# A change to a kernel

A Trainium2 kernel in raw Bass. Each change is traced through the code before it is run; then its result is given, and at the end why.

## The inputs

From the reference program:

~~~python
kernel_name = 'mk_flamingo_gated_d1_seqx_r8_b3ad37'
~~~

The reference program's inputs, by name, type and shape:

~~~text
x: float32 [4, 256, 256]
ctx_1024: float32 [4, 256, 128]
g_xattn: float32 [1]
g_ffn: float32 [1]
L0_xattn_in_proj_w: float32 [256, 128]
L0_xattn_conv_w: float32 [256, 4]
L0_xattn_conv_b: float32 [256]
L0_xattn_x_proj_w: float32 [40, 256]
L0_xattn_dt_proj_w: float32 [256, 8]
L0_xattn_dt_proj_b: float32 [256]
L0_xattn_A_log: float32 [256, 16]
L0_xattn_D: float32 [256]
L0_ffn_gate_w: float32 [8, 256]
L0_ffn_shared_wg: float32 [352, 256]
L0_ffn_shared_wu: float32 [352, 256]
L0_ffn_shared_wd: float32 [256, 352]
L0_ffn_exp_wg: float32 [8, 176, 256]
L0_ffn_exp_wu: float32 [8, 176, 256]
L0_ffn_exp_wd: float32 [8, 256, 176]
~~~

## The kernel

This version passes the check below. Parts that the changes do not touch are left out, as marked.

~~~python
from contextlib import ExitStack
import numpy as np
import concourse.bass as bass
from concourse import mybir
F32 = mybir.dt.float32
BF16 = mybir.dt.bfloat16
F32R = mybir.dt.float32r
U32 = mybir.dt.uint32
ALU = mybir.AluOpType
ACT = mybir.ActivationFunctionType
P = 128
B, L, D = 4, 256, 256
DM, DI, DS, DC, DR = 128, 256, 16, 4, 8
EH = DI // P
LH = L // P
KT = D // P
NE, FF = 8, 176
NU = NE + 2
FCAT = NU * FF
FB = (FCAT + P - 1) // P
LASTF = FCAT - (FB - 1) * P
SCALE = 2.5
EPS = 1e-5
PC_CONVW = 0
PC_CONVB = PC_CONVW + EH * DC
PC_DTB = PC_CONVB + EH
PC_D = PC_DTB + EH
PC_ALOG = PC_D + EH
PC_GX = PC_ALOG + EH * DS
PC_GF = PC_GX + 1
NPC = PC_GF + 1
XROWS = 3 * 2 * DS
XM = XROWS + DR
WARM = (6, 20, 1, 6)
PE_STATES = 8
DA_RING, DBU_RING, PROD_RING, HT_RING = 2, 3, 3, 4
STEPS = B * DS
NS = LH
HALF = DS // NS
W = NS * EH * P
TILES = B * LH
UNITS = B * LH * NU
NSPLIT = NU // 2
GROUPS = [(0, 4), (4, 8), (8, 12), (12, FB)]
NG = len(GROUPS)
def group_last_unit(g):
    return (min(GROUPS[g][1] * P, FCAT) - 1) // FF
def part_end(p):
    return (p + 1) * HALF
def step_range(m):
    b, n = divmod(m, DS)
    half, k = divmod(n, HALF)
    return b, NS * k, half * P, (half + 1) * P
AT = {"spread_c": 0.669, "keep_ends": 0.9, "scan": 0.39, "prod": 1.713}
BEFORE = {"project": 3.496, "project_out": 4.382, "tap0": 4.519, "tap1": 5.199, "tap2": 7.081, "tanh_u": 7.435,
          "silu_u": 7.735, "xproj": 7.802, "xproj_out": 8.529, "split0": 8.98, "split1": 9.2, "split2": 9.4, "dt": 9.6, "dt_out": 10.243, "soft_exp": 10.6,
          "log_1": 11.02, "soft_log": 11.2, "log_2": 11.6, "delta0": 12.485, "delta1": 13.151, "delta2": 13.574}
SHIFT = (0, 0.019, -0.078, -0.07)
BEHIND = {"skip": -0.408, "y_sum": 1.5, "gate_y": 1.726, "to_tokens": 2.226, "residual": 2.843, "stats": 3.129, "variance": 3.347,
          "norm": 3.7, "to_features": 4.27, "to_features_out": 4.937, "features_hi": 4.947, "features_lo": 4.989,
          "logits": 4.994, "logits_out": 5.188, "route": 5.4}
CHAIN_FROM = 1.3
CHAIN = (1.003, 1.144, 0.937, 1.145, 0.93, 1.152, 1.157, 1.225)
GATE = {"z_stats": 1.097, "z_norm": 4.198, "z_gate": 5.1}
WEIGHTS_FROM, WEIGHTS_EVERY = 4, 1.5
UNIT = {"up": 0, "gate": 0.026, "mul": 0.302, "hidden": 0.321}
SHARED_FROM, ROUTED_FROM = 5, -0.3
UNITS_PER_STEP = (1.149, 1.248, 1.248, 1.252, 1.248, 1.234, 1.199, 0.916)
def unit_times():
    at = []
    for unit in range(UNITS):
        t, j = divmod(unit, NU)
        time = part_end(t) + CHAIN_FROM + (SHARED_FROM - CHAIN_FROM if j < 2 else ROUTED_FROM - CHAIN_FROM) * CHAIN[t]
        if at:
            time = max(time, at[-1] + 1 / UNITS_PER_STEP[t])
        at.append(time)
    return at
def groups_after(unit, lag):
    u0 = unit - lag
    if u0 < 0 or u0 >= UNITS:
        return []
    t, j = divmod(u0, NU)
    return [NG * t + g for g in range(NG) if group_last_unit(g) == j]
DOWN_TIME = 1.9
HOLDS = {"project": ("M", "tap2"), "xproj": ("M", "split2"), "dt": ("M", "log_2"), "y_sum": ("D", "gate_y"),
         "to_tokens": ("D", "residual"), "to_features": ("D", "to_features_out"), "logits": ("D", "route"),
         "down": ("D", "finish")}
def one_at_a_time(times):
    order, held = [], {"M": None, "D": ("gate_y", 0)}
    streams = ({task: "before" for task in BEFORE} | {task: "behind" for task in BEHIND}
               | {task: "units" for task in UNIT} | {"down": "down", "finish": "down"})
    waiting = {stream: [] for stream in ("before", "behind", "units", "down")}
    def holds(task, i):
        if task == "up":
            return ("M", "hidden") if groups_after(i, 2) else None
        return None if (task, i) == ("y_sum", 0) else HOLDS.get(task)
    def place(task, i):
        order.append((task, i))
        for bank in held:
            if held[bank] == (task, i):
                held[bank] = None
        if holds(task, i):
            bank, until = holds(task, i)
            held[bank] = (until, i)
    def may(task, i):
        return not holds(task, i) or held[holds(task, i)[0]] is None
    for time, task, i in times:
        if task in streams:
            waiting[streams[task]].append((task, i))
        else:
            place(task, i)
        moved = True
        while moved:
            moved = False
            for queue in waiting.values():
                while queue and may(*queue[0]):
                    place(*queue.pop(0))
                    moved = True
    assert not any(waiting.values())
    return order
def schedule():
    times = [(m + AT[task], task, m) for m in range(STEPS) for task in ("spread_c", "scan", "prod")]
    times += [(m + AT["keep_ends"], "keep_ends", m) for m in range(STEPS) if m % DS < HALF]
    times += [(DS * (b - 1) + at + SHIFT[b], task, b) for b in range(1, B) for task, at in BEFORE.items()]
    times += [(DS * b + at, task, b) for b in range(B) for task, at in GATE.items()]
    times += [(part_end(p) + CHAIN_FROM + (at - CHAIN_FROM) * CHAIN[p], task, p) for p in range(TILES)
              for task, at in BEHIND.items()]
    times += [(WEIGHTS_FROM + WEIGHTS_EVERY * k + late, task, k) for k in range(NSPLIT)
              for late, task in ((0.0, "weights_hi"), (0.6, "weights_lo"))]
    at = unit_times()
    for unit in range(UNITS):
        times += [(at[unit] + UNIT[task], task, unit) for task in ("up", "hidden")]
        after = at[min(unit + 1, UNITS - 1)] + (unit + 1 == UNITS)
        times += [(after + UNIT[task], task, unit) for task in ("gate", "mul")]
    for t in range(TILES - 1):
        ready = at[min(NU * t + NU + 2, UNITS - 1)]
        times += [(ready - 0.001, "down", t), (ready + DOWN_TIME, "finish", t)]
    prologue = [(task, 0) for task in (
        "load", "project", "project_out", "tap0", "tap1", "tap2", "tanh_u", "silu_u", "xproj", "xproj_out", "split0",
        "dt", "split1", "split2", "dt_out", "soft_exp", "log_1", "soft_log", "log_2")]
    prologue += [("spread_b", 0), ("spread_b", 1)]
    prologue += [(task, 0) for task in ("delta0", "delta1", "delta2", "first")]
    return prologue + one_at_a_time(sorted(times)) + [("flush", UNITS), ("finish", TILES - 1)]
def mixer(nc, ctxT, x, params, w_in, w_x, w_dt, w_gate, w_up, w_down, ident_in, sel_in, out):
    order = schedule()
    with ExitStack() as stack:
        def sb(name, shape, dt=F32):
            return stack.enter_context(nc.sbuf_tensor(name, shape, dt))
        def ps(name, shape, dt=F32):
            return stack.enter_context(nc.psum_tensor(name, shape, dt))
        def sem(name):
            return stack.enter_context(nc.semaphore(name))
# ... lines 153 to 157 left out
        wdt = sb("wdt", [P, DI])
        wg = sb("wg", [P, KT, NE])
        wup = sb("wup", [P, NU - NSPLIT, KT, 2 * FF])
        whi = sb("whi", [P, NSPLIT, KT, 2 * FF], F32R)
        wlo = sb("wlo", [P, NSPLIT, KT, 2 * FF], F32R)
        wdn = sb("wdn", [P, FB, D])
        ident = sb("ident", [P, P])
        sel = sb("sel", [P, 2 * DS, P], BF16)
        zeros = sb("zeros", [P, 512], BF16)
        cwh = sb("cwh", [P, EH * DC + EH])
        aneg = sb("aneg", [P, EH * DS])
        aexp = sb("aexp", [P, EH * DS])
        gtanh = sb("gtanh", [P, 2])
        gates = sb("gates", [P, 2])
        minus_half = sb("minus_half", [P, B * LH])
        zst = sb("zst", [P, B * LH, 6])
        zmv = sb("zmv", [P, B * LH, 2])
        zve = sb("zve", [P, B * LH])
        zrs = sb("zrs", [P, B * LH])
        zn = sb("zn", [P, LH, L])
        zt = sb("zt", [P, LH, L])
        sz = sb("sz", [P, LH, L])
        xh = sb("xh", [P, EH, L])
        u = sb("u", [P, 2, EH, L])
        xdbl = sb("xdbl", [P, L])
        parts = sb("parts", [XROWS, 2, L], BF16)
        dln = sb("dln", [P, EH, L])
        drel = sb("drel", [P, EH, L])
        dy = sb("dy", [P, EH, L])
        dnc = sb("dnc", [P, EH, L])
        dsum, tu = dnc, drel
        delta = sb("delta", [P, 2, EH, L])
        du = sb("du", [P, 2, EH, L])
        uD = sb("uD", [P, EH, P])
        bb = sb("bb", [P, 2, DS, L])
        dbu = sb("dbu", [P, DBU_RING, W])
        hs = sb("hs", [P, 2, W])
        prod = sb("prod", [P, PROD_RING, W])
        acc = sb("acc", [P, 2, W])
        ends = sb("ends", [P, HALF, NS * EH])
        yg = sb("yg", [P, EH, L])
        x2 = x_sb
        st2 = sb("st2", [P, LH, 6])
        mv2 = sb("mv2", [P, LH, 2])
        ve2 = sb("ve2", [P, LH])
        rs2 = sb("rs2", [P, LH])
        hn = sb("hn", [P, LH, D])
        hnT = sb("hnT", [P, 2, KT, L])
        hnhi = sb("hnhi", [P, 2, KT, P], F32R)
        hnlo = sb("hnlo", [P, 2, KT, P], F32R)
        score = sb("score", [P, 2 * NE])
        rest = sb("rest", [P, 2 * NE])
        top = sb("top", [P, 8])
        den = sb("den", [P, 1])
        rden = sb("rden", [P, 1])
        znb = sb("znb", [P, B * LH])
        znh = sb("znh", [P, B * LH])
        nb2 = sb("nb2", [P, LH])
        wtok = sb("wtok", [P, 2, LH, NE])
        tg = sb("tg", [P, 2, FF])
        ag = sb("ag", [P, 2, FF])
# ... lines 219 to 221 left out
        brows = nc.dram_tensor("brows", (B, DS, L), F32).ap()
        psA = ps("psA", [P, DA_RING, W])
        psC = ps("psC", [P, 2, 512])
        psM = ps("psM", [P, 512])
        psU = ps("psU", [P, 2, 512])
        psD = ps("psD", [P, D])
# ... lines 228 to 238 left out
        s_zst, s_zmv, s_zve, s_zrs, s_zn, s_zt, s_sz = (sem("s_zst"), sem("s_zmv"), sem("s_zve"), sem("s_zrs"),
                                                       sem("s_zn"), sem("s_zt"), sem("s_sz"))
        s_xin, s_xh, s_tap, s_tu, s_u = sem("s_xin"), sem("s_xh"), sem("s_tap"), sem("s_tu"), sem("s_u")
        s_xdbl, s_xd, s_hi, s_rest, s_parts = sem("s_xdbl"), sem("s_xd"), sem("s_hi"), sem("s_rest"), sem("s_parts")
        s_dy = sem("s_dy")
        s_dtp, s_abs, s_dnc, s_del = sem("s_dtp"), sem("s_abs"), sem("s_dnc"), sem("s_del")
        s_delta, s_du, s_uD = sem("s_delta"), sem("s_du"), sem("s_uD")
        s_relu, s_exp, s_ln = sem("s_relu"), sem("s_exp"), sem("s_ln")
# ... lines 247 to 257 left out
        staged = hcat.rearrange("p t c -> p (t c)").rearrange("p (u k f) -> p u k f", u=NSPLIT, k=KT)
        Wh = cwh[:, 0:EH * DC].rearrange("p (h k) -> p h k", h=EH)
        def tile(ap):
            return ap.rearrange("p (s h l) -> p s h l", s=NS, h=EH)
        def soft(b):
            return psM[:, :] if b else psC[:, 1, :]
        def on_pe(m):
            return m < part_end(0)
        def added(m):
            if on_pe(m):
                return s_nsum, m + 1
            part, k = divmod(m - HALF, HALF)
            return s_add, (HALF - 1) * part + max(k, 1)
        def ends_of(m):
            return HALF * (m // DS) + m % HALF + 1
        def finish_delta(engine, task, i):
            if task == "delta0":
                engine.wait_ge(s_dnc, i + 1)
                engine.wait_ge(s_relu, i + 1)
                engine.tensor_tensor(dsum[:, :, :], drel[:, :, :], dnc[:, :, :], ALU.subtract).then_inc(s_del, 1)
            elif task == "delta1":
                engine.wait_ge(s_del, i + 1)
                engine.wait_ge(s_ln, i + 1)
                if i >= 2:
                    engine.wait_ge(s_dA, DS * (i - 1))
                    engine.wait_ge(s_dbu, DS * (i - 1))
                engine.tensor_tensor(delta[:, i % 2], dln[:, :, :], dsum[:, :, :], ALU.add).then_inc(s_delta, 1)
            else:
                engine.wait_ge(s_delta, i + 1)
                engine.wait_ge(s_u, i + 1)
                engine.tensor_tensor(du[:, i % 2], delta[:, i % 2], u[:, i % 2], ALU.mult).then_inc(s_du, 1)
        block = stack.enter_context(nc.Block())
        @block.sync
        def _(sp):
# ... lines 292 to 298 left out
            for b in range(1, B):
                sp.dma_start(x_sb[:, b], x[b].rearrange("(h p) d -> p h d", p=P)).then_inc(d_x, 16)
            for task, i in order:
                if task == "xproj":
                    sp.wait_ge(s_xd, i + 1)
                    sp.dma_start(brows[i], xdbl[0:DS, :]).then_inc(d_brow, 16)
                elif task == "dt":
                    sp.wait_ge(d_brow, 16 * (i + 1))
                    if i == 0:
# ... lines 308 to 329 left out
        def _(pe):
            psM_read, psD_read = [], []
            def take_misc(reader, value):
                if psM_read:
                    pe.wait_ge(*psM_read.pop())
                psM_read.append((reader, value))
            def take_sum(reader, value):
                if psD_read:
                    pe.wait_ge(*psD_read.pop())
                psD_read.append((reader, value))
            def down(g):
                t, q = divmod(g, NG)
                if g == 0:
                    pe.wait_ge(d_wdn, 32)
                if q == 0:
                    take_sum(s_fin, t + 1)
                pe.wait_ge(s_ht, g + 1)
                for f in range(*GROUPS[q]):
                    m = P if f < FB - 1 else LASTF
                    c = (f - GROUPS[q][0]) * P
                    last = pe.matmul(psD[:, :], hT[0:m, g % HT_RING, c:c + P], wdn[0:m, f, :],
                                     start=(f == 0), stop=(f == FB - 1))
                last.then_inc(s_dn, 1)
            def spread_b(k):
                pe.wait_ge(s_parts, 1)
                for i in range(4):
                    last = pe.matmul(psU[:, k, i * P:(i + 1) * P], sel[0:XROWS, 4 * k + i, :], parts[:, 0, 0:P],
                                     start=True, stop=True)
                last.then_inc(s_bps, 1)
            def keep_warm(n):
                for _ in range(n):
                    pe.matmul(psC[:, 0, :], zeros[:, 0:P], zeros[:, :], start=True, stop=True)
            pe.wait_ge(s_blank, 1)
            keep_warm(WARM[0])
            for task, i in order:
                if i == 0 and task in ("xproj", "dt", "spread_b"):
                    keep_warm(WARM[("project", "xproj", "dt", "spread_b").index(task)])
                if task == "project":
                    take_misc(s_tap, EH * (DC - 1) * (i + 1))
                    if i == 0:
                        pe.wait_ge(d_ctx0, 16)
                        pe.wait_ge(d_win, 16)
                    if i == 1:
                        pe.wait_ge(d_ctx, 16)
                    for h in range(EH):
                        last = pe.matmul(psM[:, h * L:(h + 1) * L], win[:, h * P:(h + 1) * P], ctx_sb[:, i, :],
                                         start=True, stop=True)
                    last.then_inc(s_xin, 1)
                elif task == "xproj":
                    take_misc(s_parts, i + 1)
                    if i == 0:
                        pe.wait_ge(d_wx, 16)
                    pe.wait_ge(s_u, i + 1)
                    for h in range(EH):
                        last = pe.matmul(psM[0:XM, 0:L], wx[:, h, :], u[:, i % 2, h, :], start=(h == 0), stop=(h == EH - 1))
                    last.then_inc(s_xdbl, 1)
                elif task == "dt":
                    if i == 0:
                        pe.wait_ge(d_wdt, 16)
                    else:
                        take_misc(s_dnc, i + 1)
                    pe.wait_ge(s_xd, i + 1)
                    for h in range(EH):
                        last = pe.matmul(soft(i)[:, h * L:(h + 1) * L], wdt[XROWS:XM, h * P:(h + 1) * P],
                                         xdbl[XROWS:XM, :], start=True, stop=True)
                    last.then_inc(s_dtp, 1)
                elif task == "spread_b":
                    if i == 0:
                        pe.wait_ge(d_sel, 16)
                    spread_b(i)
                elif task == "spread_c":
# ... lines 401 to 412 left out
                    last.then_inc(s_cps, 1)
                elif task == "prod" and on_pe(i):
                    if i == 0:
                        pe.wait_ge(d_id, 16)
                        take_sum(s_yg, 1)
                    pe.wait_ge(s_prod, i + 1)
                    for j in range(LH):
                        last = pe.matmul(psD[:, :], ident[:, :], prod[:, i % PROD_RING, j * EH * P:(j + 1) * EH * P],
                                         start=(i == 0 and j == 0), stop=False)
                    last.then_inc(s_nsum, 1)
                elif task == "y_sum":
                    half = i % LH
                    if i == 0:
                        pe.wait_ge(s_uD, 1)
                        pe.matmul(psD[:, :], ident[:, :], uD[:, :, :].rearrange("p h l -> p (h l)"),
                                  start=False, stop=True).then_inc(s_ys, 1)
                    else:
                        take_sum(s_yg, i + 1)
                        pe.wait_ge(s_uD, i + 1)
                        pe.matmul(psD[:, :], ident[:, :], uD[:, :, :].rearrange("p h l -> p (h l)"),
                                  start=True, stop=False)
                        pe.wait_ge(*added(part_end(i) - 1))
                        for j in range(NS):
                            last = pe.matmul(psD[:, :], ident[:, :], acc[:, i % 2, j * EH * P:(j + 1) * EH * P],
                                             start=False, stop=(j == NS - 1))
                        last.then_inc(s_ys, 1)
                elif task == "to_tokens":
# ... lines 440 to 464 left out
                if task in ("up", "flush"):
                    for unit in ([i] if task == "up" else range(UNITS, UNITS + 4)):
                        for g in groups_after(unit, 2):
                            t, q = divmod(g, NG)
                            take_misc(s_ht, g + 1)
                            pe.wait_ge(s_mul, unit - 1)
                            for f in range(*GROUPS[q]):
                                m = P if f < FB - 1 else LASTF
                                c = (f - GROUPS[q][0]) * P
                                last = pe.transpose(psM[0:m, c:c + P], hcat[:, t % 2, f * P:f * P + m], ident[:, :])
                            last.then_inc(s_tr, 1)
                        if unit < UNITS:
                            t, j = divmod(unit, NU)
                            b, lh = divmod(t, LH)
                            if unit == 0:
# ... lines 480 to 491 left out
                            else:
# ... lines 493 to 496 left out
                                for k in range(KT):
                                    h_hi, h_lo = hnhi[:, t % 2, k, :], hnlo[:, t % 2, k, :]
                                    w_hi, w_lo = whi[:, j // 2, k, :], wlo[:, j // 2, k, :]
                                    pe.matmul(dst, h_hi, w_hi, start=(k == 0), stop=False)
                                    pe.matmul(dst, h_hi, w_lo, start=False, stop=False)
                                    last = pe.matmul(dst, h_lo, w_hi, start=False, stop=(k == KT - 1))
                            last.then_inc(s_up, 1)
                        for g in groups_after(unit, 3):
                            if g // NG == TILES - 1:
                                down(g)
                elif task == "down":
                    for g in range(NG * i, NG * (i + 1)):
                        down(g)
        @block.scalar
        def _(act):
            act.dma_start(win[:, :], w_in).then_inc(d_win, 16)
            act.dma_start(par[:, :], params).then_inc(d_par, 16)
            def exps(m):
# ... lines 515 to 523 left out
                dst = tile(psA[:, m % DA_RING])
                if m % DS in (0, 1) and m >= DS:
                    act.copy(dst[:, :, :, 0], tile(zeros[:, 0:NS * EH])[:, :, :, 0])
                c = 1 if l0 == 0 else 0
                for j in range(NS):
                    for h in range(EH):
                        last = act.activation(dst[:, j, h, c:], delta[:, b % 2, h, l0 + c:l1], ACT.Exp,
                                              scale=aneg[:, h * DS + s0 + j:h * DS + s0 + j + 1])
                last.then_inc(s_dA, 1)
            def copy_b(k):
                act.wait_ge(s_bps, k + 1)
                act.copy(bb[:, 0, 4 * k:4 * k + 4, 0:P], psU[:, k].rearrange("p (s l) -> p s l", l=P)).then_inc(s_bb, 1)
            for task, i in order:
                if task == "load":
                    act.preload_act_table_set("exp_and_others")
                    act.wait_ge(d_par, 16)
                    act.activation(gtanh[:, :], par[:, PC_GX:PC_GX + 2], ACT.Tanh).then_inc(s_gt, 1)
                    act.activation(aexp[:, :], par[:, PC_ALOG:PC_ALOG + EH * DS], ACT.Exp).then_inc(s_aexp, 1)
                elif task == "project_out":
                    act.wait_ge(s_xin, i + 1)
                    if i == 0:
                        act.wait_ge(s_half, 1)
                    else:
                        act.wait_ge(s_u, i)
                    for h in range(EH):
                        act.activation(xh[:, h, :], psM[:, h * L:(h + 1) * L], ACT.Identity,
                                       scale=Wh[:, h, DC - 1:DC],
                                       bias=cwh[:, EH * DC + h:EH * DC + h + 1]).then_inc(s_xh, 1)
                elif task == "tanh_u":
                    act.wait_ge(s_tap, EH * (DC - 1) * (i + 1))
                    if i >= 1:
                        act.wait_ge(s_del, i)
                    act.activation(tu[:, :, :], xh[:, :, :], ACT.Tanh).then_inc(s_tu, 1)
                    if i == 0:
                        act.preload_act_table_set("natural_log_exp_and_others")
                elif task == "xproj_out":
                    act.wait_ge(s_xdbl, i + 1)
                    if i >= 1:
                        act.wait_ge(s_dtp, i)
                        act.wait_ge(d_brow, 16 * i)
                    act.copy(xdbl[0:XM, :], psM[0:XM, 0:L]).then_inc(s_xd, 1)
                    if i >= 2:
                        act.wait_ge(s_cps, DS * (i - 1))
                    if i == 2:
                        act.wait_ge(s_bps, PE_STATES // 4)
                    act.wait_ge(s_xd, i + 1)
                    act.copy(parts[:, i % 2, :], xdbl[0:XROWS, :]).then_inc(s_hi, 1)
                elif task == "dt_out":
                    act.wait_ge(s_dtp, i + 1)
                    act.wait_ge(s_u, i + 1)
                    for h in range(EH):
                        last = act.activation(drel[:, h, :], soft(i)[:, h * L:(h + 1) * L], ACT.Relu,
                                              bias=par[:, PC_DTB + h:PC_DTB + h + 1])
                    last.then_inc(s_relu, 1)
                    act.wait_ge(s_relu, i + 1)
                    for h in range(EH):
                        last = act.activation(soft(i)[:, h * L:(h + 1) * L], soft(i)[:, h * L:(h + 1) * L], ACT.Abs,
                                              bias=par[:, PC_DTB + h:PC_DTB + h + 1])
                    last.then_inc(s_abs, 1)
                elif task == "soft_exp":
                    if i >= 1:
                        act.preload_act_table_set("natural_log_exp_and_others")
                    act.wait_ge(s_abs, i + 1)
                    act.activation(soft(i), soft(i), ACT.Exp, scale=-1.0).then_inc(s_exp, 1)
                elif task == "soft_log":
                    act.wait_ge(s_dy, i + 1)
                    if i >= 1:
                        act.wait_ge(s_delta, i)
                    act.activation(dln[:, :, :].rearrange("p h l -> p (h l)"), soft(i), ACT.Ln, bias=1.0).then_inc(s_ln, 1)
                elif task == "skip":
                    b, half = divmod(i, LH)
                    act.wait_ge(s_u, b + 1)
                    if i >= 1:
                        act.wait_ge(s_ys, i)
                    for h in range(EH):
                        last = act.activation(uD[:, h, :], u[:, b % 2, h, half * P:(half + 1) * P], ACT.Copy,
                                              scale=par[:, PC_D + h:PC_D + h + 1])
                    last.then_inc(s_uD, 1)
                elif task == "spread_b":
                    copy_b(i)
# ... lines 604 to 622 left out
                elif task == "z_gate":
                    act.wait_ge(s_zn, LH * (i + 1))
                    act.activation(zt[:, :, :], zn[:, :, :], ACT.Tanh, scale=0.5).then_inc(s_zt, 1)
                elif task == "norm":
                    b, h = divmod(i, LH)
# ... lines 628 to 633 left out
                elif task == "to_features_out":
                    b, h = divmod(i, LH)
                    act.wait_ge(s_hT2, i + 1)
                    if b >= 2:
                        act.wait_ge(s_up, LH * NU * (b - 1))
                    c = slice(h * P, (h + 1) * P)
                    act.copy(hnT[:, b % 2, :, c], psB).then_inc(s_hnT, 1)
                elif task == "features_hi":
                    b, h = divmod(i, LH)
                    act.wait_ge(s_hnT, i + 1)
                    if i >= 2:
                        act.wait_ge(s_up, NU * (i - 1))
                    act.copy(hnhi[:, i % 2], hnT[:, b % 2, :, h * P:(h + 1) * P]).then_inc(s_hnhi, 1)
                elif task == "weights_hi":
# ... lines 648 to 653 left out
                elif task == "gate":
                    act.wait_ge(s_up, i + 1)
                    if i >= 2:
                        act.wait_ge(s_ag, i - 1)
                    act.activation(tg[:, i % 2, :], psU[:, i % 2, 0:FF], ACT.Tanh, scale=0.5).then_inc(s_tanh, 1)
                if task in ("hidden", "flush"):
                    for unit in ([i] if task == "hidden" else range(UNITS, UNITS + 4)):
                        for g in groups_after(unit, 2):
                            q = g % NG
# ... lines 663 to 665 left out
                            full = sum(1 for f in range(*GROUPS[q]) if f < FB - 1) * P
                            last = act.copy(hT[:, g % HT_RING, 0:full], psM[:, 0:full])
                            if q == NG - 1:
                                last = act.copy(hT[0:LASTF, g % HT_RING, full:full + P], psM[0:LASTF, full:full + P])
                            last.then_inc(s_ht, 1)
        @block.vector
        def _(dve):
            links = [0]
            def link(ins):
                links[0] += 1
                ins.then_inc(s_chain, 1)
                dve.wait_ge(s_chain, links[0])
            def mul(unit):
                t, j = divmod(unit, NU)
                b, lh = divmod(t, LH)
                if unit == 0:
                    dve.wait_ge(s_wlo, NSPLIT)
                if j == 0 and t >= 2:
                    dve.wait_ge(s_tr, NG * (t - 1))
                dve.wait_ge(s_ag, unit + 1)
# ... lines 686 to 695 left out
            def after_last():
                dve.wait_ge(s_chain, links[0])
            def chained(ins):
                links[0] += 1
                ins.then_inc(s_chain, 1)
            for task, i in order:
                if task == "load":
                    dve.memset(zeros[:, :], 0.0).then_inc(s_blank, 1)
                    dve.memset(psA.rearrange("p r (c l) -> p r c l", l=P)[:, :, :, 0:1], 0.0).then_inc(s_zero, 1)
                    dve.memset(minus_half[:, :], -0.5).then_inc(s_mh, 1)
                    chained(dve.memset(score[:, NE:2 * NE], -1.0))
                    dve.wait_ge(d_par, 16)
                    dve.tensor_scalar(cwh[:, :], par[:, PC_CONVW:PC_DTB], 0.5, None, ALU.mult).then_inc(s_half, 1)
                    dve.wait_ge(s_gt, 1)
                    dve.tensor_scalar(gates[:, :], gtanh[:, :], 0.5, None, ALU.mult).then_inc(s_gates, 1)
                    dve.wait_ge(s_aexp, 1)
                    dve.tensor_scalar(aneg[:, :], aexp[:, :], -1.0, None, ALU.mult).then_inc(s_aneg, 1)
                elif task in ("tap0", "tap1", "tap2"):
                    k = int(task[-1])
                    back = DC - 1 - k
                    dve.wait_ge(s_xh, EH * (i + 1))
                    if i == 0:
                        dve.wait_ge(s_half, 1)
                    for h in range(EH):
                        if k >= 1:
                            dve.wait_ge(s_tap, EH * ((DC - 1) * i + k - 1) + h + 1)
                        dve.scalar_tensor_tensor(xh[:, h, back:L], psM[:, h * L:(h + 1) * L - back],
                                                 Wh[:, h, k:k + 1], xh[:, h, back:L],
                                                 ALU.mult, ALU.add).then_inc(s_tap, 1)
                elif task == "silu_u":
                    dve.wait_ge(s_tu, i + 1)
                    if i >= 2:
                        dve.wait_ge(s_uD, LH * (i - 1))
                        dve.wait_ge(s_du, i - 1)
                    dve.scalar_tensor_tensor(u[:, i % 2], tu[:, :, :], 1.0, xh[:, :, :], ALU.add,
                                             ALU.mult).then_inc(s_u, 1)
                elif task[:-1] == "split":
                    m1, m2 = 2 * 2 * DS, 2 * DS
                    if task == "split0":
                        dve.wait_ge(s_hi, i + 1)
                        dve.tensor_tensor(psM[0:m1, 0:L], psM[0:m1, 0:L], parts[0:m1, i % 2, :], ALU.subtract).then_inc(s_rest, 1)
                    elif task == "split1":
                        dve.wait_ge(s_rest, i + 1)
                        chained(dve.tensor_copy(parts[0:m1, i % 2, :], psM[0:m1, 0:L]))
                    else:
                        after_last()
                        dve.tensor_tensor(parts[0:m2, i % 2, :], psM[0:m2, 0:L], parts[0:m2, i % 2, :],
                                          ALU.subtract).then_inc(s_parts, 1)
                elif task == "log_1":
                    dve.wait_ge(s_exp, i + 1)
                    if i >= 1:
                        dve.wait_ge(s_del, i)
                    dve.tensor_scalar(dy[:, :, :].rearrange("p h l -> p (h l)"), soft(i), 1.0, None,
                                      ALU.add).then_inc(s_dy, 1)
                elif task == "log_2":
                    dve.wait_ge(s_dy, i + 1)
                    dve.wait_ge(s_ln, i + 1)
                    if i >= 1:
                        dve.wait_ge(s_delta, i)
                    dve.scalar_tensor_tensor(dnc[:, :, :].rearrange("p h l -> p (h l)"),
                                             dy[:, :, :].rearrange("p h l -> p (h l)"), -1.0, soft(i), ALU.add,
                                             ALU.subtract).then_inc(s_dnc, 1)
                elif task[:-1] == "delta" and i == 0:
                    finish_delta(dve, task, i)
                elif task == "scan":
# ... lines 761 to 763 left out
                    if i >= 2:
                        dve.wait_ge(s_prod, i - 1)
                    if i >= 2 and (i - 2) % DS < HALF:
                        dve.wait_ge(s_ends, ends_of(i - 2))
                    if l0 == 0:
                        dve.tensor_tensor_scan(hs[:, i % 2], psA[:, i % DA_RING], dbu[:, i % DBU_RING], 0.0,
                                               ALU.mult, ALU.add).then_inc(s_scan, 1)
                    else:
                        dve.wait_ge(s_ends, ends_of(i))
                        for c in range(NS * EH):
                            row = slice(c * P, (c + 1) * P)
                            last = dve.tensor_tensor_scan(hs[:, i % 2, row], psA[:, i % DA_RING, row],
                                                          dbu[:, i % DBU_RING, row], ends[:, i % HALF, c:c + 1],
                                                          ALU.mult, ALU.add)
                        last.then_inc(s_scan, 1)
                elif task == "prod":
# ... lines 780 to 797 left out
                elif task == "z_gate":
                    dve.wait_ge(s_zt, i + 1)
                    dve.scalar_tensor_tensor(sz[:, :, :], zt[:, :, :], 1.0, zn[:, :, :], ALU.add,
                                             ALU.mult).then_inc(s_sz, 1)
                elif task == "gate_y":
                    b, h = divmod(i, LH)
                    l0, l1 = h * P, (h + 1) * P
# ... lines 805 to 810 left out
                elif task == "residual":
# ... lines 812 to 816 left out
                    dve.scalar_tensor_tensor(x2[:, b, h].rearrange("p (k d) -> p k d", k=EH), psB, gates[:, 0:1],
                                             x_sb[:, b, h].rearrange("p (k d) -> p k d", k=EH), ALU.mult,
                                             ALU.add).then_inc(s_x2, 1)
                elif task == "stats":
                    b, h = divmod(i, LH)
# ... lines 822 to 829 left out
                elif task == "route":
                    b, h = divmod(i, LH)
                    dve.wait_ge(s_rex, i + 1)
                    link(dve.tensor_scalar(psB[:, 0, NE:2 * NE], psB[:, 0, 0:NE], 1.0, None, ALU.add))
                    dve.reciprocal(score[:, 0:NE], psB[:, 0, NE:2 * NE])
                    link(dve.reciprocal(psB[:, 0, 2 * NE:3 * NE], psB[:, 0, NE:2 * NE]))
                    link(dve.max(top[:, :], score[:, 0:NE]))
                    link(dve.tensor_scalar(den[:, :], top[:, 0:1], 1e-20, top[:, 1:2], ALU.add, ALU.add))
                    dve.reciprocal(rden[:, :], den[:, :])
                    link(dve.memset(top[:, 2:8], -1.0))
# ... lines 840 to 842 left out
                    if i >= 2 * LH:
                        dve.wait_ge(s_mul, NU * (i - 2 * LH + 1))
                    dve.tensor_scalar(wtok[:, b % 2, h, :], psB[:, 0, 3 * NE:4 * NE], rden[:, 0:1], SCALE, ALU.mult,
                                      ALU.mult).then_inc(s_w, 1)
                elif task == "mul":
                    mul(i)
                elif task == "gate":
                    dve.wait_ge(s_tanh, i + 1)
                    dve.scalar_tensor_tensor(ag[:, i % 2, :], tg[:, i % 2, :], 1.0, psU[:, i % 2, 0:FF], ALU.add,
                                             ALU.mult).then_inc(s_ag, 1)
                elif task == "finish":
# ... lines 854 to 857 left out
                    dve.scalar_tensor_tensor(outb[:, i % 2, :], psD[:, :], gates[:, 1:2],
                                             x2[:, b, lh, :], ALU.mult, ALU.add).then_inc(s_fin, 1)
        @block.gpsimd
        def _(pool):
            def times_b(m):
                b, s0, l0, l1 = step_range(m)
                if m % DS == 0:
                    pool.wait_ge(s_du, b + 1)
                if m < HALF and s0 < PE_STATES and s0 % 4 == 0:
                    pool.wait_ge(s_bb, s0 // 4 + 1)
                if m < HALF and s0 == PE_STATES:
                    pool.wait_ge(d_bb, 32)
                if b >= 1 and m % DS == 0:
                    pool.wait_ge(d_bb, 16 * (b + 2))
                if m >= DBU_RING:
                    pool.wait_ge(s_scan, m - DBU_RING + 1)
                shape = [P, NS, EH, l1 - l0]
                pool.tensor_tensor(tile(dbu[:, m % DBU_RING]),
                                   du[:, b % 2, :, l0:l1].unsqueeze(1).broadcast_to(shape),
                                   bb[:, b % 2, s0:s0 + NS, l0:l1].unsqueeze(2).broadcast_to(shape),
                                   ALU.mult).then_inc(s_dbu, 1)
            for task, i in order:
                if task == "first":
                    times_b(0)
                elif task == "scan":
                    if i + 1 < STEPS:
                        times_b(i + 1)
                elif task[:-1] == "delta" and i >= 1:
                    finish_delta(pool, task, i)
                elif task == "prod" and not on_pe(i) and i % HALF:
                    p = i // HALF
                    pool.wait_ge(s_prod, i + 1)
# ... lines 890 to 893 left out
                    else:
                        pool.wait_ge(*added(i - 1))
                        before = acc[:, p % 2]
                    pool.tensor_tensor(acc[:, p % 2], before, prod[:, i % PROD_RING], ALU.add).then_inc(s_add, 1)
                elif task == "z_stats":
                    pool.wait_ge(s_zmv, LH * (i + 1))
                    if i == 0:
                        pool.wait_ge(s_mh, 1)
                    c = slice(i * LH, (i + 1) * LH)
                    pool.tensor_scalar(zve[:, c], zmv[:, c, 1], EPS, None, ALU.add).then_inc(s_zve, 1)
                    pool.wait_ge(s_zve, i + 1)
                    pool.tensor_tensor(zrs[:, c], zve[:, c], minus_half[:, c], ALU.pow).then_inc(s_zrs, 1)
# ... lines 906 to 917 left out
                elif task == "variance":
# ... lines 919 to 921 left out
                    if i >= 2:
                        pool.wait_ge(s_hn, i - 1)
                    pool.tensor_scalar(ve2[:, r], mv2[:, r, 1], EPS, None, ALU.add).then_inc(s_ve2, 1)
                    pool.wait_ge(s_ve2, i + 1)
                    pool.tensor_tensor(rs2[:, r], ve2[:, r], minus_half[:, 0:1], ALU.pow).then_inc(s_rs2, 1)
# ... lines 927 to 930 left out
def kernel(**inputs):
# ... lines 932 to 935 left out
    def halves(w):
        return w.reshape(w.shape[0], -1, P).transpose(2, 1, 0)
    def channels(w):
        return w.reshape(EH, P, -1).transpose(1, 0, 2).reshape(P, -1)
    params = np.concatenate([
        channels(a["L0_xattn_conv_w"]), channels(a["L0_xattn_conv_b"]), channels(a["L0_xattn_dt_proj_b"]),
# ... lines 942 to 948 left out
    arrays = {
# ... lines 950 to 955 left out
        "w_gate": halves(a["L0_ffn_gate_w"]),
        "w_up": both.reshape(NU, 2 * FF, KT, P).transpose(3, 0, 2, 1),
        "w_down": np.concatenate([a["L0_ffn_shared_wd"].T, a["L0_ffn_exp_wd"].transpose(0, 2, 1).reshape(NE * FF, D)]),
        "ident": np.eye(P, dtype=np.float32),
# ... lines 960 to 964 left out
    args = [nc.dram_tensor(k, v.shape, mybir.dt.from_np(v.dtype), kind="ExternalInput").ap() for k, v in arrays.items()]
    out = nc.dram_tensor("out_0", (B, L, D), F32, kind="ExternalOutput").ap()
# ... lines 967 to 969 left out
~~~

## The check

Each version is built for the chip and then run in the instruction-level simulator with its race detector on. The run must end, and the outputs must be finite and agree with the reference within bounds. A version can fail by a data race, a semaphore race, a deadlock, NaN or inf, wrong values, a read of memory that it has not written, or a refusal by the build. The simulator fills memory that was never written with NaN and refuses most reads of bytes that still belong to an earlier tile.

## Change 1, to the kernel above

~~~diff
--- before.py
+++ after.py
@@ -82,7 +82,7 @@
     t, j = divmod(u0, NU)
     return [NG * t + g for g in range(NG) if group_last_unit(g) == j]
 DOWN_TIME = 1.9
-HOLDS = {"project": ("M", "tap2"), "xproj": ("M", "split2"), "dt": ("M", "log_2"), "y_sum": ("D", "gate_y"),
+HOLDS = {"project": ("M", "silu_u"), "xproj": ("M", "split2"), "dt": ("M", "log_2"), "y_sum": ("D", "gate_y"),
          "to_tokens": ("D", "residual"), "to_features": ("D", "to_features_out"), "logits": ("D", "route"),
          "down": ("D", "finish")}
 def one_at_a_time(times):
@@ -185,7 +185,7 @@
         drel = sb("drel", [P, EH, L])
         dy = sb("dy", [P, EH, L])
         dnc = sb("dnc", [P, EH, L])
-        dsum, tu = dnc, drel
+        dsum = dnc
         delta = sb("delta", [P, 2, EH, L])
         du = sb("du", [P, 2, EH, L])
         uD = sb("uD", [P, EH, P])
@@ -365,7 +365,7 @@
                 if i == 0 and task in ("xproj", "dt", "spread_b"):
                     keep_warm(WARM[("project", "xproj", "dt", "spread_b").index(task)])
                 if task == "project":
-                    take_misc(s_tap, EH * (DC - 1) * (i + 1))
+                    take_misc(s_u, i + 1)
                     if i == 0:
                         pe.wait_ge(d_ctx0, 16)
                         pe.wait_ge(d_win, 16)
@@ -551,9 +551,7 @@
                                        bias=cwh[:, EH * DC + h:EH * DC + h + 1]).then_inc(s_xh, 1)
                 elif task == "tanh_u":
                     act.wait_ge(s_tap, EH * (DC - 1) * (i + 1))
-                    if i >= 1:
-                        act.wait_ge(s_del, i)
-                    act.activation(tu[:, :, :], xh[:, :, :], ACT.Tanh).then_inc(s_tu, 1)
+                    act.activation(psM[:, :], xh[:, :, :].rearrange("p h l -> p (h l)"), ACT.Tanh).then_inc(s_tu, 1)
                     if i == 0:
                         act.preload_act_table_set("natural_log_exp_and_others")
                 elif task == "xproj_out":
@@ -727,7 +725,7 @@
                     if i >= 2:
                         dve.wait_ge(s_uD, LH * (i - 1))
                         dve.wait_ge(s_du, i - 1)
-                    dve.scalar_tensor_tensor(u[:, i % 2], tu[:, :, :], 1.0, xh[:, :, :], ALU.add,
+                    dve.scalar_tensor_tensor(u[:, i % 2], psM.rearrange("p (h l) -> p h l", h=EH), 1.0, xh[:, :, :], ALU.add,
                                              ALU.mult).then_inc(s_u, 1)
                 elif task[:-1] == "split":
                     m1, m2 = 2 * 2 * DS, 2 * DS
~~~

### Trace

1. Hunks.
 - `HOLDS["project"]` ends at `silu_u` instead of `tap2`: the schedule keeps bank M longer.
 - `tu` as an alias of `drel` is dropped; `dsum = dnc` stays.
 - PE `take_misc(s_tap, 6*(i+1))` becomes `take_misc(s_u, i + 1)`.
 - ACT `tanh_u` writes `psM[:, :]`; the wait `s_del >= i` is removed.
 - DVE `silu_u` reads `psM` in place of `tu`.

2. Are the new operands legal? `psM` is [128, 512] fp32, 2 KiB per partition, one bank. ScalarE may write 4-byte elements there. `silu_u` has one tensor from PSUM (`psM`) and one from SBUF (`xh`), and the Trainium skill's PSUM page allows one PSUM tensor input. The shapes are 2 x 256 = 512. Legal.

3. Does the tanh write meet another access of bank M? ACT waits `s_tap >= 6(i+1)`, the sum of all six tap increments, so every DVE read is complete. The taps waited `s_xh`, so the `project_out` reads are complete too. `silu_u` waits `s_tu >= i+1`. The next PE user of the bank pops `(s_u, i+1)` and waits for it. Closed by `take_misc(s_u, i + 1)`.

4. The removed `s_del` wait also shielded `drel`: does `dt_out(i)` overwrite it under `delta0(i-1)`? For i=1, `dt_out` waits `s_u >= 2`. On DVE, `silu_u(1)` follows `delta1(0)`, which waits `s_del >= 1`. Closed. For i=2, `delta0(1)` is on Pool. `times_b(16)` waits `s_du >= 2`, which implies `s_del >= 2`; batch 1's first exps and scans precede `dt_out(2)` in the order. The waits of `exps` and the first lines of `scan` are left out, so this link is not fully shown. No fault is established here.

5. Does the longer hold change the order harmfully? `one_at_a_time` blocks an `up` that has transposes (`groups_after(i, 2)`) while M is held, and the whole units stream waits behind it. `down` is in another stream and needs only D. Group last units are 511//176=2, 1023//176=5, 1535//176=8, 1759//176=9, so tile 0 is transposed at `up` 4, 7, 10 and 11.

6. Unit times. Unit 0: 8+1.3+3.7*1.003 = 13.011, period 1/1.149 = 0.870, so unit 7 is at 19.10 and unit 9 at 20.844. Unit 10: max(17.3+3.7*1.144 = 21.533, 20.844+0.801) = 21.645. Unit 11 is at 22.447, unit 12 at 23.248. `down` 0 is timed at[12] - 0.001 = 23.247.

7. Bank M for batch 2, offset 16 - 0.078 = 15.922. `project` is due at 19.418; `up` 7 holds M until `hidden` 7 at about 19.422, then `project` 2 is placed. `tap2` is at 23.003 and `silu_u` at 23.657.
 - Before: M frees at 23.003; `up` 10, `hidden` 10 (21.966), `up` 11 and `hidden` 11 (22.768) are overdue and placed at once, ahead of `down` 0 at 23.247.
 - After: M stays held until 23.657, so `up` 10 and `up` 11 are not placed at 23.247.

8. Could D hold `down` 0 back? For tile 1 the chain is 16+1.3+(at-1.3)*1.144: `logits` at 21.526, `route` at 21.990, which frees D. Tile 2's `y_sum` is at 24+1.3+0.2*0.937 = 25.487. D is free at 23.247, so `down` 0 is placed there, before `up` 10.

9. PE in that order: `down` 0 runs `down(0)` to `down(3)`. `down(0)` and `down(1)` need `s_ht` 1 and 2, supplied by `hidden` 4 and 7. `down(2)` executes `pe.wait_ge(s_ht, g + 1)` = 3. The third increment comes from ACT in `hidden` 10, copying the transposes of group 2 out of `psM`. PE issues those transposes only in `up` 10, which now lies behind this wait in PE's own stream. ACT's wait lines before that copy are left out, but `hidden` 10 itself sits after `up` 10 in `order`.

10. Can another engine raise `s_ht` to 3 earlier? ACT reaches `hidden` 10 only after `tanh_u` 2 and `gate` 9 and later tasks; `gate` 10 needs `s_up >= 11`, which `up` 10 gives. `hidden` 10 is the only source of the third increment, and its data are `up` 10's transposes. PE blocks for ever, or a missing ACT wait would be needed to pass it. `assert not any(waiting.values())` does not object, since all queues drain after `silu_u` 2.

11. Other windows: batch 1's hold ends before unit 0 at 13.011, so nothing earlier fails. Batch 3 is never reached.

12. Weighing: the PSUM handoff is ordered, and the `drel` question shows no fault. The misplacement of `down` 0 ahead of `up` 10 and 11 is fixed in the static order and does not depend on timing in the run. The forecast is a deadlock, with PE waiting on `s_ht >= 3`.

Verdict before the run: it deadlocks (chance of passing: 4 in 100).

### Result

The version deadlocked.

~~~text
DeadlockException: Deadlock detected!
simulate(): machine quiescent with 34 timeline(s) still parked — deadlock:
  core 0 I-1615: parked on SemWait { wait: SyncWait { sync_type: semaphore, id: 189, ant_name: Some("s_tr"), wait_mode: sem_ge_imm, wait_value: Some(3), wait_reg: None }, receive_overhead_ns: 8 }
  core 0 I-2760: parked on SemWait { wait: SyncWait { sync_type: semaphore, id: 186, ant_name: Some("s_tanh"), wait_mode: sem_ge_imm, wait_value: Some(11), wait_reg: None }, receive_overhead_ns: 7 }
  core 0 I-3897: parked on SemWait { wait: SyncWait { sync_type: semaphore, id: 165, ant_name: Some("s_prod"), wait_mode: sem_ge_imm, wait_value: Some(23), wait_reg: None }, receive_overhead_ns: 8 }
  core 0 I-389: parked on SemWait { wait: SyncWait { sync_type: semaphore, id: 190, ant_name: Some("s_ht"), wait_mode: sem_ge_imm, wait_value: Some(3), wait_reg: None }, receive_overhead_ns: 29 }
[cut]
~~~

## Trying a fix

Step 9 found it: the parked `s_ht` >= 3 is PE's `down(2)`, placed before `up` 10, and `s_tr` >= 3 is ACT's `hidden` 10. The hold to `silu_u` set it off. `down` needs an explicit order after its last copy; tile 1 has the same slip.

~~~diff
--- before.py
+++ after.py
@@ -104,4 +104,6 @@
             held[bank] = (until, i)
     def may(task, i):
+        if task == "down" and ("hidden", NU * i + NU + 1) not in order:
+            return False
         return not holds(task, i) or held[holds(task, i)[0]] is None
     for time, task, i in times:
~~~

`down` 0 now follows `hidden` 11, and `down` 1 follows `hidden` 21, released after `silu_u` 3 at 31.665. `skip` 3 at 31.344 still precedes that burst, so its `s_uD` increment is available. Both sums fit before the next `y_sum` and before the `hT` ring is reused at `hidden` 14 and 24. The remaining risk is the `drel` ordering of step 4, which rests on left-out waits, likely sufficient. Chance of passing: 86 in 100.

The patched version passed the check.

The run confirms that the order ends without a deadlock, and reports no race on `drel`; the patched version was not run on a chip. The patch cures the fault for every tile. It gives up the freedom to place a tile's `down` ahead of its last copy in `order`. Reading `s_tr` >= 3 as ACT's `hidden` 10 rests on left-out wait lines, and is likely. The try named the wrong second tile. `DS * (b - 1)` is 32 for batch 3, so `silu_u` 3 is at 39.665, not 31.665. `hidden` 21 is at 30.780 with bank M free, so `down` 1 at 31.260 was never ahead of it. The second slip is tile 2's: the guard holds `down` 2 back until `hidden` 31, released after `silu_u` 3, which is before `y_sum` 4 at 41.486 and before `hidden` 34 reuses the `hT` ring. The guard was tested across all tiles together, not for tile 2 alone.

## Why change 1 failed

The rule comes from the printed PE stream: an engine issues in `order`, so a wait must not stand before the only instructions of its own stream that lead to its increment. Before the change no explicit edge protected this. Bank M was free at `tap2`, 23.003, and the overdue units were placed ahead of `down` 0 by 0.244 of a step. A chip would hang too.

The trace in hindsight. Steps 5 to 10 decided it, with step 9 naming the exact wait. Recounted, the times 13.011, 20.844, 21.645, 23.003, 23.247, 23.657 and the D window 21.990 to 25.487 hold. Step 7 is off slightly: "`hidden` 7 at about 19.422" is 19.424, still after 19.418.

Step 11 stopped at batch 3 as never reached. A repair has to reach it: `down` 2 is due at 39.265, between `tap2` 3 at 39.011 and `silu_u` 3 at 39.665, while `up` 30 and `up` 31, due at 37.668 and 38.467, wait for bank M.

Step 4's `drel` question for batch 2 rested on left-out lines of `exps` and `scan`. The patched version kept the removal of the `s_del` wait and passed with the race detector on, which agrees with step 4. No second fault showed.

To carry over. When a change lengthens how long a static scheduler holds a PSUM bank, recompute which queued tasks slip past tasks of other streams that wait for their results. In the shared order a wait must come after the instructions of its own stream that lead to its increment, and resource holds alone do not enforce that.
